# A change to a kernel

A Trainium2 kernel in raw Bass for eight cores. Each change is traced through the code before it is run; then its result is given, and at the end why.

## The inputs

From the reference program:

~~~python
kernel_name = 'mk_recurrent_d1_jaxref_2048_2eecd5'
~~~

The reference program's inputs, by name, type and shape, before any split over the cores:

~~~text
L0_attn_x: float32 [8, 2048, 2048]
L0_attn_cache_k: float32 [2, 4096, 4, 1, 128]
L0_attn_cache_v: float32 [2, 4096, 4, 1, 128]
L0_attn_wqkv: float32 [3072, 2048]
L0_attn_wo: float32 [2048, 2048]
L0_attn_norm_w: float32 [2048]
L0_ffn_w_gate: float32 [8192, 2048]
L0_ffn_w_up: float32 [8192, 2048]
L0_ffn_w_down: float32 [2048, 8192]
L0_ffn_ln_weight: float32 [8192]
~~~

## The kernel

This version passes the check below. Parts that the changes do not touch are left out, as marked.

~~~python
from contextlib import ExitStack
import numpy as np
import ml_dtypes
import concourse.bass as bass
import concourse.mybir as mybir
from concourse.bass_utils import run_bass_kernel_spmd
# ... lines 7 to 12 stand in the diff
AX = mybir.AxisListType
NCORES = 8
S = 2048
D = 2048
DQK = 3072
DI = 8192
HD = 128
NH = 16
NKV = 4
NT = S // 128
# ... lines 23 to 28 stand in the diff
PI1 = float(np.float32(TPI))
# ... lines 30 to 35 left out
NEL = float(D * DI)
# ... lines 37 to 39 left out
def qkv_schedule():
    seq = [("A", 0), ("V", 0), ("B", 0), ("C", 0), ("X", 0), ("mm", 0), ("A", 1), ("V", 1), ("tab",),
# ... lines 42 to 48 left out
        for back, what in ((3, "C"), (3, "X"), (2, "B"), (1, "V"), (0, "A")):
# ... lines 50 to 61 left out
def att_schedule(k):
    seq = [("sc", 0)]
# ... lines 64 to 66 left out
    for hh in range(4 * NH):
# ... lines 68 to 70 left out
        if qb > 0:
            seq += [(what, qb - 1, j) for what, j in slots.get(h, [])]
            if h >= 4:
                first = sum(many[:h - 4])
                seq += [("wo", qb - 1, n // 4, n % 4) for n in range(first, first + many[h - 4])]
            for _ in range(2):
                if k < 128:
                    seq.append(("piece", k))
                    k += 1
        seq.append(("pv", hh))
# ... lines 81 to 87 stand in the diff
BATCH = {}
for _item in QKV + ATT:
    if _item[0] in ("X", "ot"):
# ... lines 91 to 95 left out
NBATCH_QKV = sum(k[0] in ("X", "tp") for k in BATCH)
def fills_before(hh):
    qb, h = divmod(hh, NH)
# ... lines 99 to 104 stand in the diff
        self.n = 0
class Chain:
    def __init__(self, eng, own):
        self.eng, self.own, self.last = eng, own, None
    def wait(self):
        if self.last is not None:
            self.eng.wait_ge(self.last.h, self.last.n)
    def done(self, inst, sem=None):
        sem = sem or self.own
        inst.then_inc(sem.h, 1)
        sem.n += 1
        self.last = sem
SEMS = (
    "dve act c_ident c_neg c_norm c_freq c_tpos red sin tab vset "
# ... lines 119 to 140 stand in the diff
        return nc.dram_tensor(name, shape, dt, kind=kind).ap()
    x_d = dram("x", [S, D], F32, "ExternalInput")
    wqkvT_d = dram("wqkvT", [D, DQK], F32, "ExternalInput")
    woT_d = dram("woT", [D, D], F32, "ExternalInput")
    wg_d = dram("wg", [NB, 128, NF * 512], F32, "ExternalInput")
    wu_d = dram("wu", [NB, 128, NF * 512], F32, "ExternalInput")
    wd_d = dram("wd", [NI, 128, D], F32, "ExternalInput")
# ... lines 148 to 158 left out
    xf_d = dram("xf", [NT, 128, D], BF16, "Internal")
    qT_d = dram("qT", [4, 128, 4, S], BF16, "Internal")
    sA_d = dram("sA", [S, D], BF16, "Internal")
    h_d = dram("h", [NT, 128, DI], BF16, "Internal")
    dw_d = dram("dw", [128, NI, D], F8, "Internal")
# ... lines 164 to 181 stand in the diff
        return stat[name][:, i:i + 1]
    arena = nc.alloc_sbuf_tensor("arena", [128, ARENA // 2], BF16)
    places = {}
    def at(name, off, cols, dt):
        key = (name, off, cols)
        if key not in places:
# ... lines 188 to 193 stand in the diff
        return at("v", VT + t * 1032, 516, BF16).rearrange("p (g n) -> p g n", n=129)[:, :, 0:128]
    def v129(c, g):
        return at("v", VT + c * 1032 + g * 258, 129, BF16)
# ... lines 197 to 203 stand in the diff
        return at("xf", XF + t * 4096 + f * 256, 128, BF16)
# ... lines 205 to 208 left out
    def prob(hh, c, c0, n):
# ... lines 210 to 223 stand in the diff
        return banks[i].ap()[:, c0:c0 + n] if i >= 4 else quad.ap()[:, i * 512 + c0:i * 512 + c0 + n]
# ... lines 225 to 230 left out
    GM = [(g, m) for g in range(3) for m in range(6)]
# ... lines 232 to 254 stand in the diff
        def load_piece(k):
            e.dma_start(wp(k), wsrc(k)).then_inc(s[f"pc_in{k % 2}"].h, 16)
        def load_q(k):
# ... lines 258 to 263 stand in the diff
        e.dma_start(freq, bass.AP(freq_d.tensor, 0, [[0, 128], [1, 64]])).then_inc(s["c_freq"].h, 16)
        e.dma_start(tpos, tpos_d).then_inc(s["c_tpos"].h, 16)
        e.dma_start(neg, neg_d).then_inc(s["c_neg"].h, 16)
# ... lines 267 to 269 left out
        for item in QKV:
# ... lines 271 to 273 left out
            elif item[0] == "X":
                t = item[1]
                e.wait_ge(s["tev"].h, BATCH[item + (1,)] + 1)
                e.dma_start(xf_d[t], at("xft", XF + t * 4096, 2048, BF16)).then_inc(s["xf_st"].h, 16)
            elif item[0] == "tp":
                t, m = UNITS[item[1]]
                ts = GROUPS[GROUP_OF[t]]
                if m < 4 and t == ts[-1]:
# ... lines 282 to 284 left out
                    e.dma_start(qT_d[m][:, :, ts[0] * 128:ts[0] * 128 + n], src).then_inc(
# ... lines 286 to 293 left out
        e.wait_ge(s["mm"].h, len(UNITS))
# ... lines 295 to 297 left out
        for item in ATT:
# ... lines 299 to 302 left out
            elif item[0] == "piece":
                e.wait_ge(s["pc"].h, item[1] + 1)
# ... lines 305 to 312 stand in the diff
                e.wait_ge(s["woe"].h, wo_n + 1)
                e.dma_start(sA_d[t * 128:(t + 1) * 128, o * 512:(o + 1) * 512],
                            at("sas", SAS + (wo_n % 4) * 1024, 512, BF16)).then_inc(s[f"sa_st{wo_n % 4}"].h, 16)
                wo_n += 1
# ... lines 317 to 364 stand in the diff
            e.dma_start(at("hr", HR, DI, BF16), h_d[t]).then_inc(s["hr_in"].h, 16)
            if t > 0:
                finish(e, s, t - 1)
        finish(e, s, NT - 1)
# ... lines 369 to 377 stand in the diff
            i = k % 2
            if k >= 2:
                e.wait_ge(s["osum"].h, k - 1)
                e.dma_start(out_d[((k - 2) // 4) * 128:((k - 2) // 4 + 1) * 128, ((k - 2) % 4) * 512:((k - 2) % 4 + 1) * 512],
                            at("xr", XR + i * 2048, 512, F32)).then_inc(s[f"out_st{i}"].h, 16)
# ... lines 383 to 387 left out
            if k == NT * 4 - 1:
                for z in (k - 1, k):
                    e.wait_ge(s["osum"].h, z + 1)
                    e.dma_start(out_d[t * 128:(t + 1) * 128, (z % 4) * 512:(z % 4 + 1) * 512],
                                at("xr", XR + (z % 2) * 2048, 512, F32)).then_inc(s[f"out_st{z % 2}"].h, 16)
# ... lines 393 to 403 left out
        done = 0
# ... lines 405 to 426 left out
        for nb in range(NB):
# ... lines 428 to 431 left out
    def tensor_program(e, s):
# ... lines 433 to 443 left out
        for item in QKV:
# ... lines 445 to 476 left out
        for item in ATT:
# ... lines 478 to 519 left out
            elif item[0] == "wo":
# ... lines 521 to 526 left out
                else:
                    e.wait_ge(s["woe"].h, max(wo_n - 3, 48))
                    e.wait_ge(s["ex"].h, fills_before(64))
                    dst = wo_n % 4
                e.wait_ge(s["tev"].h, BATCH[("ot", qb, j, 1)] + 1)
                e.wait_ge(s[f"wo_in{k % 2}"].h, (k // 2 + 1) * 32)
                for f in range(NF):
                    mm = e.matmul(bank(dst), at("qof", QOF + j * 4096 + f * 256, 128, BF16),
                                  at("wo", WO + (k % 2) * 16384 + f * 1024, 512, BF16),
                                  start=(f == 0), stop=(f == NF - 1))
                mm.then_inc(s["wom"].h, 1)
                wo_n += 1
                if wo_n == 48:
                    e.wait_ge(s["wsum"].h, 1)
# ... lines 541 to 576 stand in the diff
            if n >= 2:
                e.wait_ge(s["htev"].h, n - 1)
            for i in range(8):
                mm = e.transpose(banks[6 + n % 2].ap().bitcast(BF16)[:, i * 128:(i + 1) * 128],
                                 at("hb", HB + ((b // 2) % 2) * 4096 + ((b % 2) * 8 + i) * 256, 128, BF16), ident)
            mm.then_inc(s["htm"].h, 1)
        for b in range(8):
            turn(0, b)
        for t in range(NT):
            e.wait_ge(s["htev"].h, 8 * (t + 1))
            for half in range(2):
# ... lines 588 to 603 stand in the diff
            c.wait()
            c.done(v.tensor_tensor(tmp, r, r, ALU.mult))
# ... lines 606 to 611 left out
        def tables():
# ... lines 613 to 615 left out
            ki = at("ki", TMP + 4096, 1024, I16)
            r = [at("ared", TMP + 6144 + i * 4096, 1024, F32) for i in range(2)]
            c.wait()
            c.done(v.tensor_tensor(ang.rearrange("p (t n) -> p t n", n=64),
                                   bass.AP(tpos.tensor, 0, [tpos.ap[0], [1, NT], [0, 64]]),
                                   bass.AP(freq.tensor, 0, [freq.ap[0], [0, NT], [1, 64]]), ALU.mult))
            for half in range(2):
                if half == 1:
                    c.wait()
                    c.done(v.tensor_scalar(ang, ang, HPI1, HPI2, ALU.add, ALU.add))
# ... lines 626 to 642 left out
            c.done(v.tensor_scalar_mul(ct, ct, st("c_ax", t)))
            c.done(v.tensor_scalar_mul(stb, stb, st("c_ax", t)))
# ... lines 645 to 650 left out
        for item in QKV:
# ... lines 652 to 656 left out
                c.done(v.tensor_reduce(st("c_min", t), xt(t), axis=AX.X, op=ALU.min))
# ... lines 658 to 661 left out
                c.done(v.tensor_single_scalar(m, st("c_sum", t), 1.0 / D, ALU.mult))
# ... lines 663 to 665 left out
                c.done(v.scalar_tensor_tensor(st("c_t2", t), st("c_ssq", t), 1.0 / D, t1, ALU.mult, ALU.subtract),
                       s["var"])
# ... lines 668 to 676 left out
                c.done(v.scalar_tensor_tensor(t1, st("c_min", t), -1.0, m, ALU.mult, ALU.add))
                c.wait()
                c.done(v.scalar_tensor_tensor(t2, st("c_max", t), m, t1, ALU.subtract, ALU.max))
# ... lines 680 to 684 left out
                c.done(v.tensor_scalar(st("c_sp", t), t2, 127.0, r, ALU.mult, ALU.mult))
                c.wait()
                c.done(v.tensor_scalar(st("c_bp", t), m, st("c_sp", t), -1.0, ALU.mult, ALU.mult), s["spb"])
# ... lines 688 to 701 left out
            elif what == "rope":
# ... lines 703 to 710 left out
                v.wait_ge(s["mm"].h, i + 1)
# ... lines 712 to 723 left out
            elif what == "tp":
# ... lines 725 to 728 left out
                src = tbank(BATCH[item])[:, 0:512].rearrange("p (h n) -> p h n", n=128)
                if m == 4:
                    dst = at("kTall", KT, NKV * S, BF16).rearrange("p (h n) -> p h n", n=S)[:, :, t * 128:(t + 1) * 128]
                else:
# ... lines 733 to 735 left out
                    dst = at("qs", QS + (stores % 2) * 6144, 4 * n, BF16).rearrange("p (h n) -> p h n", n=n)[
# ... lines 737 to 742 stand in the diff
        for item in ATT:
            what = item[0]
            if what == "pv":
                hh = item[1]
                qb, h = divmod(hh, NH)
                for jp in range(2):
# ... lines 749 to 753 left out
                    dst = ob(qb, 2 * jp, 4096).rearrange("p (j n) -> p j n", n=2048)[:, :, h * 128:(h + 1) * 128]
# ... lines 755 to 765 left out
                c.done(v.tensor_scalar(st("o_t2", n), st("o_ssq", n), 1.0 / D, 1e-5, ALU.mult, ALU.add), s["ovar"])
# ... lines 767 to 776 left out
                c.done(v.tensor_scalar(t1, st("o_sp", n), r, 1e-5, ALU.mult, ALU.max))
                c.wait()
                c.done(v.tensor_single_scalar(st("o_ax", n), t1, INV127, ALU.mult))
                c.done(v.reciprocal(t2, t1))
                c.wait()
                c.done(v.tensor_scalar(st("o_sp", n), t2, 127.0, r, ALU.mult, ALU.mult))
# ... lines 783 to 788 left out
            elif what == "ot":
                _, qb, j = item
                if qb > 0 and j == 0:
# ... lines 792 to 797 stand in the diff
# ... lines 798 to 802 left out
                if wo_n == 48:
# ... lines 804 to 809 left out
                    c.done(v.reciprocal(wsc[:, 2:4], wsc[:, 0:2]), s["wsc"])
# ... lines 811 to 869 stand in the diff
        c.done(v.reduce_max(stat["h_mx"], hmx.rearrange("p (t n) -> p t n", n=NB), axis=AX.X))
        c.wait()
        c.done(v.tensor_scalar(t2, stat["h_ss"], 1.0 / DI, 1e-6, ALU.mult, ALU.add), s["hvar"])
        v.wait_ge(s["hrr"].h, 1)
        small_rsqrt(r, t2, t1)
        c.wait()
        c.done(v.tensor_tensor(t1, stat["h_mx"], r, ALU.mult))
# ... lines 877 to 881 left out
        c.done(v.scalar_tensor_tensor(stat["h_sp"], t2, 127.0, r, ALU.mult, ALU.mult))
        c.wait()
        c.done(v.tensor_scalar(stat["h_ad"], t1, INV127, wsc[:, 4:5], ALU.mult, ALU.mult), s["hsp"])
        def turned(t, b):
            n = t * 8 + b
            v.wait_ge(s["htm"].h, n + 1)
            if b == 0 and t >= 2:
                v.wait_ge(s["dm"].h, 2 * (t - 1))
            c.done(v.tensor_copy(at("hfb", HF + (t % 2) * 16384 + b * 2048, 1024, BF16),
                                 banks[6 + n % 2].ap().bitcast(BF16)), s["htev"])
        def quantize(t, q):
            n = t * 4 + q
            if q == 0:
                v.wait_ge(s["hr_in"].h, (t + 1) * 16)
            c.wait()
            c.done(v.tensor_scalar_mul(at("hi", HI, 2048, I16), at("hrq", HR + q * 4096, 2048, BF16), st("h_sp", t)))
            if n >= 2:
                v.wait_ge(s["htm"].h, (n - 1) * 2)
            c.wait()
            c.done(v.tensor_copy(at("hbq", HB + (n % 2) * 4096, 2048, BF16), at("hi", HI, 2048, I16)), s["hb"])
        def combine(t, n):
# ... lines 903 to 905 left out
            v.wait_ge(s["gsil"].h, k + 1)
            v.wait_ge(s[f"sa_in{i}"].h, (k // 2 + 1) * 16)
            c.done(v.tensor_tensor(go, go, sa, ALU.mult))
# ... lines 909 to 915 stand in the diff
# ... lines 916 to 932 left out
    def scalar_program(a, s):
        c = Chain(a, s["act"])
# ... lines 935 to 940 stand in the diff
# ... lines 941 to 953 left out
            elif what == "tab":
                for half in range(2):
                    a.wait_ge(s["red"].h, half + 1)
# ... lines 957 to 980 left out
        a.wait_ge(s["mm"].h, len(UNITS))
# ... lines 982 to 984 left out
        for item in ATT:
            what = item[0]
            if what == "sc":
# ... lines 988 to 991 left out
                for fill in range(2 * qb + 2):
# ... lines 993 to 997 left out
                    else:
                        for half in range(2):
                            cc = (fill - 2 * qb) * 2 + half
                            w = 512 - cc * 128
                            c.done(a.activation(prob(hh, 4 * qb + cc, cc * 128, w),
                                                bank((n % 2) * 2 + half, cc * 128, w), ACT.Exp, scale=SCALE),
# ... lines 1004 to 1009 stand in the diff
                a.wait_ge(s["pve"].h, 32 * (qb + 1))
                c.wait()
                c.done(a.activation(at("sq", SQ, D, BF16), ob(qb, j), ACT.Square, accum_out=st("o_ssq", n)), s["osq"])
                a.wait_ge(s["ovar"].h, n + 1)
# ... lines 1014 to 1065 stand in the diff
        c.done(a.activation(stat["h_r"], stat["h_r"], ACT.Exp, scale=-0.5), s["hrr"])
        a.wait_ge(s["hsp"].h, 1)
        for t in range(NT):
            for n in range(4):
                k = t * 4 + n
                a.wait_ge(s["dm"].h, 2 * t + n // 2 + 1)
# ... lines 1072 to 1114 left out
~~~

## The check

Each version is built for the chip and then run in the instruction-level simulator with its race detector on. The run must end, and the outputs must be finite and agree with the reference within bounds. A version can fail by a data race, a semaphore race, a deadlock, NaN or inf, wrong values, a read of memory that it has not written, or a refusal by the build. The simulator fills memory that was never written with NaN and refuses most reads of bytes that still belong to an earlier tile.

## Change 1, to the kernel above

~~~diff
--- before.py
+++ after.py
@@ -7,6 +7,7 @@
 F32 = mybir.dt.float32
 BF16 = mybir.dt.bfloat16
 I16 = mybir.dt.int16
+F16 = mybir.dt.float16
 F8 = mybir.dt.float8e4
 ALU = mybir.AluOpType
 ACT = mybir.ActivationFunctionType
@@ -23,6 +24,7 @@
 NF = D // 128
 NI = DI // 128
 NB = DI // 512
+NQD = NB * 8
 INV127 = float(np.float32(1.0) / np.float32(127.0))
 SCALE = float(np.float32(1.0) / np.sqrt(np.float64(HD)).astype(np.float32))
 TPI = 2 * np.pi
@@ -81,7 +83,9 @@
     seq += [("piece", i) for i in range(k, 128)]
     seq += [("onA", 3, 0), ("onA", 3, 1), ("onB", 3, 0), ("ot", 3, 0), ("onA", 3, 2), ("onB", 3, 1), ("ot", 3, 1),
             ("onA", 3, 3), ("onB", 3, 2), ("ot", 3, 2), ("onB", 3, 3), ("ot", 3, 3)]
-    seq += [("wo", 3, n // 4, n % 4) for n in range(16)]
+    for n in range(16):
+        seq += [("wo", 3, n // 4, n % 4), ("first", n)]
+    seq += [("sums", p) for p in range(4)]
     return seq
 QKV, NPQ = qkv_schedule()
 ATT = att_schedule(NPQ)
@@ -99,6 +103,27 @@
     return sum(NH * (2 * b + 2) for b in range(qb)) + h * (2 * qb + 2)
 def unit_evictions(i):
     return sum(UNITS[n][1] < 5 for n in range(i + 1)), sum(UNITS[n][1] == 5 for n in range(i + 1))
+MADE = {}
+for _q in range(NQD + 1):
+    _names = [("P1", _q), ("P2", _q)] if _q < NQD else []
+    _names += [("P4", _q - 1), ("P3", _q - 1)] if _q > 0 else []
+    _names += [("P6", _q), ("P5", _q), ("P7", _q)] if _q < NQD else []
+    for _n in _names:
+        MADE[_n] = len(MADE) + 1
+def quad_pieces(q):
+    nb, p = divmod(q, 8)
+    out = [("w", nb + 1, i // 4, i % 4) for i in (2 * p, 2 * p + 1)] if nb + 1 < NB else []
+    if q < 56:
+        out += [("s", i) for i in range(q * 128 // 56, (q + 1) * 128 // 56)]
+    elif 57 <= q < 120:
+        out += [("d", i) for i in range((q - 57) * 128 // 63, (q - 56) * 128 // 63)]
+    return out
+FIRST = [("w", 0, i // 4, i % 4) for i in range(16)]
+PIECES = FIRST + [p for q in range(NQD) for p in quad_pieces(q)]
+PNO = {p: n for n, p in enumerate(PIECES)}
+CNO = {p: n for n, p in enumerate(p for p in PIECES if p[0] != "s")}
+def pieces_done(n):
+    return sum(p[0] != "s" for p in PIECES[:n]), sum(p[0] == "s" for p in PIECES[:n])
 class Sem:
     def __init__(self, handle):
         self.h = handle
@@ -119,22 +144,24 @@
     "x_in0 x_in1 xs var rr spb xi xb tmm tev xf_st wq_in0 wq_in1 mm evq evv rot qs_st0 qs_st1 "
     "pc_in0 pc_in1 pc qh_in0 qh_in1 qh_in2 scm ex pvm pve osq ovar orr oxi oq wo_in0 wo_in1 wom woe "
     "sa_st0 sa_st1 sa_st2 sa_st3 wsum wtm wsc "
-    "xf_in fp_in0 fp_in1 fp_in2 fp_in3 ci tern gm um silu hprod hsq hln h_st0 h_st1 h_st2 h_st3 lnw_in0 lnw_in1 "
-    "dsum dtm dwsc d8 d8_st0 d8_st1 "
-    "hvar hrr hsp dw_in0 dw_in1 dw_in2 dw_in3 dw_in4 dw_in5 dw_in6 dw_in7 hr_in hb htm htev dm gsil "
+    "xa_in0 xa_in1 xa_in2 xa_in3 xa_in4 xa_in5 xa_in6 xa_in7 asum fp_in0 fp_in1 fp_in2 fp_in3 ci tern t1 t2 t3 t4 "
+    "prod cp1 cp2 cp3 si0 si1 g0 u1 u0 hprod hsq hln h_st0 h_st1 h_st2 lnw_in0 lnw_in1 "
+    "dsum dtot dtm dwsc d8 d8_st0 d8_st1 "
+    "hvar hrr hsp dw_in0 dw_in1 dw_in2 dw_in3 dw_in4 dw_in5 dw_in6 dw_in7 dw_in8 hr_in hb htm htev dm gsil "
     "xr_in0 xr_in1 sa_in0 sa_in1 osum out_st0 out_st1"
 ).split()
 KT, VT, WP = 0, 16384, 32896
 XF, WQ, XT, XI, XB, QS, RT, RQ, CT, ST = 49280, 114816, 147584, 163968, 168064, 172160, 184448, 188544, 191616, 195712
 TMP = 131200
-PR, QH, OB, QOF, WO, OI, QO, SQ, SAS, NRM = 49280, 82048, 94336, 127104, 143488, 176256, 180352, 184448, 188544, 192640
-X2 = [t * 4096 for t in range(8)] + [49280 + t * 4096 for t in range(8)]
-TW = [82048, 98432, 114816, 131200]
-FP = [WP, WP + 8192, 147584, 155776]
-D8, CI, SG, HS, LNW, HSQ = 163968, 196736, 188544, 190592, 194688, 168064
-DW = [82048, 98432, 0, 16384, 49280, 65664, 114816, 131200]
-HF, HR, HI, HB, XR, SA, GO = 147584, WP, 180352, 184448, 192640, 196736, 198784
-ARENA = 204928
+PR, QH, OB, QOF, WO, OI, QO, SQ, SAS, NRM = 49280, 82048, 94336, 127104, 143488, 176256, 180352, 184448, 188544, 200704
+XA = [49280 + p * 14336 for p in range(3)] + [94336 + p * 14336 for p in range(5)]
+WB = [0, 166016]
+FP = [WP, WP + 4096, WP + 8192, WP + 12288]
+HS, SG0, D8, CI, SB, LNW, SG1 = 28672, 31744, 92288, 194688, 198784, 204928, 206976
+DWO = [f * 2048 for f in range(14)] + [XA[i // 7] + (i % 7) * 2048 for i in range(50)]
+HF, HR, HI, HB, XR, SA, GO = 153728, WP, 194688, 186496, 198784, 202880, 204928
+ARENA = 208064
+EARLY = 204928
 def build_program():
     nc = bass.Bass("TRN2", target_bir_lowering=False)
     def dram(name, shape, dt, kind):
@@ -164,18 +191,13 @@
     def small(name, cols, dt=F32):
         return nc.alloc_sbuf_tensor(name, [128, cols], dt).ap()
     ident = small("ident", 128, BF16)
-    neg = small("neg", 128, BF16)
     onesq = small("onesq", 128)
-    freq = small("freq", 64)
-    tpos = small("tpos", NT)
-    names = ("c_sum c_ssq c_max c_min c_m c_t1 c_t2 c_r c_ax c_sp c_bp c_ag c_au "
-             "o_ssq o_r o_ax o_sp o_t1 o_t2 h_ss h_mx h_r h_ax h_sp h_t1 h_t2 h_ad").split()
+    names = "c_ax c_ag c_au o_ssq o_r o_ax o_sp o_t1 o_t2 h_ss h_mx h_r h_ax h_sp h_t1 h_t2 h_ad".split()
     stat = {n: small(n, NT) for n in names}
     o_inv = small("o_inv", 4)
     hss = small("hss", NT * NB)
     hmx = small("hmx", NT * NB)
-    wacc = small("wacc", 128)
-    dacc = small("dacc", 64)
+    dacc = small("dacc", 128)
     wtot = small("wtot", 4)
     wsc = small("wsc", 8)
     def st(name, i):
@@ -188,6 +210,12 @@
             a = arena.ap()[:, off // 2:off // 2 + cols * (4 if dt == F32 else 1 if dt == F8 else 2) // 2]
             places[key] = a if dt == BF16 else a.bitcast(dt)
         return places[key]
+    for i, n in enumerate("c_sum c_ssq c_max c_min c_m c_t1 c_t2 c_r c_sp c_bp".split()):
+        stat[n] = at(n, EARLY + i * 64, NT, F32)
+    tpos = at("tpos", EARLY + 640, NT, F32)
+    freq = at("freq", EARLY + 704, 64, F32)
+    neg = at("neg", EARLY + 960, 128, BF16)
+    wacc = at("wacc", EARLY + 1216, 128, F32)
     def kT(g, c):
         return at("kT", KT + (g * S + c * 128) * 2, 128, BF16)
     def vdst(t):
@@ -197,7 +225,7 @@
     def wp(k):
         return at("wp", WP + (k % 2) * 8192, 2048, F32)
     def fp(k):
-        return at("fp", FP[k % 4], 2048, F32)
+        return at("fp", FP[k % 4], 1024, F32)
     def xt(t):
         return at("xt", XT + (t % 2) * 8192, 2048, F32)
     def xf(t, f):
@@ -210,14 +238,19 @@
         return at("pr", PR + (hh % 2) * 16384 + c * 1024 + c0 * 2, n, BF16)
     def ob(qb, j, n=2048):
         return at("ob", OB + (qb % 2) * 16384 + j * 4096, n, BF16)
-    def x2(t, f):
-        return at("x2", X2[t] + f * 256, 128, BF16)
-    def tw(nb, w, f):
-        return at("tw", TW[(nb % 2) * 2 + w] + f * 1024, 512, BF16)
+    def xa(p, i, f=0, n=128):
+        return at("xa", XA[p] + i * 2048 + f * 256, n, BF16 if i < 3 else F16)
+    def wb(nb, i, f=0, n=512):
+        return at("wb", WB[nb % 2] + i * 4096 + f * 512, n, F8)
     def hs(k):
-        return at("hs", HS + (k % 4) * 1024, 512, BF16)
+        return at("hs", HS + (k % 3) * 1024, 512, BF16)
+    def sb(i):
+        return at("sb", SB + i * 2048, 512, F32)
+    def unit(k):
+        q, i = divmod(k, 2)
+        return q // 8, 2 * (q % 8) + 1 - i
     def dw(f, n):
-        return at("dw", DW[f // 8] + (f % 8) * 2048 + n * 512, 512, F8)
+        return at("dw", DWO[f] + n * 512, 512, F8)
     banks = [nc.alloc_psum_tensor(f"bank{i}", [128, 512], F32) if i >= 4 else None for i in range(8)]
     quad = nc.alloc_psum_tensor("quad", [128, 2048], F32)
     def bank(i, c0=0, n=512):
@@ -232,23 +265,11 @@
     def wsrc(k):
         w, i = divmod(k, 64)
         return (wg_d, wu_d)[w][i // 4][:, (i % 4) * 2048:(i % 4 + 1) * 2048]
-    def next_pieces(nb, t):
-        out = []
-        if t % 2 == 1 and nb + 1 < NB:
-            out.append(("w", nb + 1, t // 8, (t // 2) % 4))
-        if t % 2 == 0:
-            out.append(("s", nb * 8 + t // 2) if nb < 8 else ("d", (nb - 8) * 8 + t // 2))
-        return out
-    FIRST = [("w", 0, w, q) for w in range(2) for q in range(4)]
-    PIECES = FIRST + [p for nb in range(NB) for t in range(NT) for p in next_pieces(nb, t)]
-    PNO = {p: n for n, p in enumerate(PIECES)}
-    CNO = {p: n for n, p in enumerate(p for p in PIECES if p[0] != "s")}
     def psrc(p):
         if p[0] == "w":
-            return (wg_d, wu_d)[p[2]][p[1]][:, p[3] * 2048:(p[3] + 1) * 2048]
-        return wd_d[p[1]]
-    def pieces_done(n):
-        return sum(p[0] != "s" for p in PIECES[:n]), sum(p[0] == "s" for p in PIECES[:n])
+            _, nb, j, r = p
+            return (wg_d, wu_d)[r % 2][nb][:, ((r // 2) * 4 + j) * 1024:((r // 2) * 4 + j + 1) * 1024]
+        return wd_d[p[1] // 2][:, (p[1] % 2) * 1024:(p[1] % 2 + 1) * 1024]
     def sync_program(e, s):
         def load_x(t):
             e.dma_start(xt(t), x_d[t * 128:(t + 1) * 128, :]).then_inc(s[f"x_in{t % 2}"].h, 16)
@@ -258,6 +279,21 @@
             qb, hg = divmod(k, 4)
             dst = at("qh", QH + (k % 3) * 4096, 2048, BF16).rearrange("p (h n) -> p h n", n=512)
             e.dma_start(dst, qT_d[hg][:, :, qb * 512:(qb + 1) * 512]).then_inc(s[f"qh_in{k % 3}"].h, 16)
+        def load_fp(n):
+            if n >= 4:
+                cis, sums = pieces_done(n - 3)
+                e.wait_ge(s["ci"].h, cis)
+                if sums:
+                    e.wait_ge(s["dsum"].h, sums)
+            e.dma_start(fp(n), psrc(PIECES[n])).then_inc(s[f"fp_in{n % 4}"].h, 16)
+        def load_xa(p):
+            for dst, src in ((xa(p, 0, 0, 2048), xf_d[2 * p]), (xa(p, 2, 0, 1024), xf_d[2 * p + 1][:, 1024:2048]),
+                             (at("a21", XA[p] + 6 * 2048, 1024, BF16), xf_d[2 * p + 1][:, 0:1024])):
+                e.dma_start(dst, src).then_inc(s[f"xa_in{p}"].h, 16)
+        def load_dw(g):
+            f0, f1 = (0, 14) if g == 0 else (7 * g + 7, min(7 * g + 14, NI))
+            e.dma_start(at("dwg", DWO[f0], (f1 - f0) * D, F8).rearrange("p (f n) -> p f n", n=D),
+                        dw_d[:, f0:f1, :]).then_inc(s[f"dw_in{g}"].h, 16)
         load_x(0)
         load_x(1)
         e.dma_start(ident, ident_d).then_inc(s["c_ident"].h, 16)
@@ -305,8 +341,8 @@
                 if item[1] + 2 < 128:
                     load_piece(item[1] + 2)
                 elif item[1] == 127:
-                    for n in range(2):
-                        e.dma_start(fp(n), psrc(PIECES[n])).then_inc(s[f"fp_in{n}"].h, 16)
+                    for n in range(4):
+                        load_fp(n)
             elif item[0] == "wo":
                 _, qb, o, j = item
                 t = qb * 4 + j
@@ -317,48 +353,43 @@
                 if item[1:] == (3, 0, 0):
                     e.wait_ge(s["pvm"].h, 128)
                     e.wait_ge(s["pve"].h, 128)
-                    for t2 in range(NT):
-                        e.dma_start(at("x2t", X2[t2], 2048, BF16), xf_d[t2]).then_inc(s["xf_in"].h, 16)
+                    for p in range(4):
+                        load_xa(p)
+            elif item[0] == "first" and item[1] + 4 < 16:
+                load_fp(item[1] + 4)
+        for n in range(16, 20):
+            load_fp(n)
         e.wait_ge(s["wom"].h, 64)
-        def load_fp(n):
-            if n >= 4:
-                cis, sums = pieces_done(n - 3)
-                e.wait_ge(s["ci"].h, max(cis, 1))
-                if sums:
-                    e.wait_ge(s["dsum"].h, sums)
-            e.dma_start(fp(n), psrc(PIECES[n])).then_inc(s[f"fp_in{n % 4}"].h, 16)
-        for n in range(2, len(FIRST) + 2):
-            load_fp(n)
-        n = len(FIRST) + 2
-        for nb in range(NB):
-            for t in range(NT):
-                for p in next_pieces(nb, t):
+        for p in range(4, 8):
+            load_xa(p)
+        n = 20
+        for q in range(NQD + 2):
+            if q >= 2:
+                store_h(e, s, 2 * q - 4)
+                store_h(e, s, 2 * q - 3)
+            if q < NQD:
+                for p in quad_pieces(q):
                     if n < len(PIECES):
                         load_fp(n)
                         n += 1
-                k = nb * NT + t
-                if k >= 1:
-                    store_h(e, s, k - 1)
-                if t % 2 == 1 and nb >= 8:
-                    f = (nb - 8) * 8 + t // 2
-                    e.wait_ge(s["d8"].h, f + 1)
-                    e.dma_start(dw_d[:, f, :], at("d8", D8 + (f % 2) * 2048, 2048, F8)).then_inc(
-                        s[f"d8_st{f % 2}"].h, 16)
-        store_h(e, s, NB * NT - 1)
-        for i in range(2):
-            e.wait_ge(s[f"d8_st{i}"].h, 32 * 16)
-        for g in range(8):
-            if g < 2:
-                e.wait_ge(s["um"].h, (NB - 1) * NT)
-                e.wait_ge(s["gm"].h, (NB - 1) * NT)
-            else:
-                e.wait_ge(s["um"].h, NB * NT)
-            e.dma_start(at("dwg", DW[g], 16384, F8).rearrange("p (f n) -> p f n", n=D),
-                        dw_d[:, g * 8:(g + 1) * 8, :]).then_inc(s[f"dw_in{g}"].h, 16)
+                for p in quad_pieces(q):
+                    if p[0] == "d":
+                        i = p[1]
+                        e.wait_ge(s["d8"].h, i + 1)
+                        e.dma_start(dw_d[:, i // 2, (i % 2) * 1024:(i % 2 + 1) * 1024],
+                                    at("d8", D8 + (i % 2) * 1024, 1024, F8)).then_inc(s[f"d8_st{i % 2}"].h, 16)
+            if q == 120:
+                for i in range(2):
+                    e.wait_ge(s[f"d8_st{i}"].h, 64 * 16)
+            if 120 <= q <= NQD:
+                e.wait_ge(s["prod"].h, MADE[("P3", q - 1)])
+                load_dw(q - 120)
+        for i in range(3):
+            e.wait_ge(s[f"h_st{i}"].h, (NB * NT - i + 2) // 3 * 16)
         for i in range(4):
-            e.wait_ge(s[f"h_st{i}"].h, NB * NT // 4 * 16)
             e.wait_ge(s[f"sa_st{i}"].h, 16 * 16)
         e.wait_ge(s["ci"].h, len(CNO))
+        e.wait_ge(s["hsq"].h, NB * NT)
         for t in range(NT):
             if t > 0:
                 e.wait_ge(s["hb"].h, 4 * t)
@@ -369,9 +400,9 @@
         for i in range(2):
             e.wait_ge(s[f"out_st{i}"].h, NT * 2 * 16)
     def store_h(e, s, k):
-        nb, t = divmod(k, NT)
+        nb, t = unit(k)
         e.wait_ge(s["hln"].h, k + 1)
-        e.dma_start(h_d[t][:, nb * 512:(nb + 1) * 512], hs(k)).then_inc(s[f"h_st{k % 4}"].h, 16)
+        e.dma_start(h_d[t][:, nb * 512:(nb + 1) * 512], hs(k)).then_inc(s[f"h_st{k % 3}"].h, 16)
     def finish(e, s, t):
         for n in range(4):
             k = t * 4 + n
@@ -541,36 +572,57 @@
                     e.wait_ge(s["woe"].h, 48)
                     e.matmul(bank(6, 0, 2), onesq, wtot[:, 0:2], start=True, stop=True).then_inc(s["wtm"].h, 1)
         e.wait_ge(s["woe"].h, 64)
-        e.wait_ge(s["wsc"].h, 1)
         e.wait_ge(s["tev"].h, NBATCH)
-        e.wait_ge(s["xf_in"].h, NT * 16)
-        for nb in range(NB):
-            for t in range(NT):
-                k = nb * NT + t
-                gi, ui = (2 * k) % 8, (2 * k + 1) % 8
-                if t == 0:
-                    e.wait_ge(s["tern"].h, tern_before(nb, 0))
-                if k >= 4:
-                    e.wait_ge(s["silu"].h, k - 3)
-                for f in range(NF):
-                    mm = e.matmul(bank(gi), x2(t, f), tw(nb, 0, f), start=(f == 0), stop=(f == NF - 1))
-                mm.then_inc(s["gm"].h, 1)
-                if t == 0:
-                    e.wait_ge(s["tern"].h, tern_before(nb, 1))
-                if k >= 4:
-                    e.wait_ge(s["hprod"].h, k - 3)
-                for f in range(NF):
-                    mm = e.matmul(bank(ui), x2(t, f), tw(nb, 1, f), start=(f == 0), stop=(f == NF - 1))
-                mm.then_inc(s["um"].h, 1)
-                if k == 8 * NT:
-                    e.wait_ge(s["dsum"].h, 65)
-                    e.wait_ge(s["silu"].h, k - 2)
-                    e.wait_ge(s["hprod"].h, k - 2)
-                    e.matmul(bank((2 * k + 2) % 8, 0, 1), onesq, wtot[:, 2:3], start=True, stop=True).then_inc(
-                        s["dtm"].h, 1)
-                    e.wait_ge(s["dwsc"].h, 1)
-        e.wait_ge(s["silu"].h, NB * NT)
+        def product(name, q, dst, a, b, start):
+            nb, p = divmod(q, 8)
+            for f in range(8):
+                mm = e.matmul(bank(dst), xa(p, a, f), wb(nb, b, f), start=(start and f == 0), stop=(f == 7),
+                              skip_group_check=not start)
+            mm.then_inc(s["prod"].h, 1)
+        for q in range(NQD + 1):
+            nb, p = divmod(q, 8)
+            x, y, w = q % 2, 2 + q % 2, 4 + q % 2
+            if q < NQD:
+                if nb == 0:
+                    e.wait_ge(s[f"xa_in{p}"].h, 48)
+                    e.wait_ge(s["asum"].h, 4 * p + 4)
+                if p == 0:
+                    e.wait_ge(s["tern"].h, 16 * (nb + 1))
+                if q >= 2:
+                    e.wait_ge(s["si1"].h, q - 1)
+                product("P1", q, x, 0, 0, True)
+                if q >= 2:
+                    e.wait_ge(s["si0"].h, q - 1)
+                product("P2", q, y, 1, 1, True)
+            if q > 0:
+                if q % 8 == 1:
+                    e.wait_ge(s["t4"].h, 4 * ((q - 1) // 8 + 1))
+                e.wait_ge(s["cp3"].h, q)
+                product("P4", q - 1, 1 - x, 2, 6, False)
+                e.wait_ge(s["u1"].h, q)
+                product("P3", q - 1, 4 + (q - 1) % 2, 6, 2, False)
+            if q < NQD:
+                if p == 0:
+                    e.wait_ge(s["t2"].h, 4 * (nb + 1))
+                e.wait_ge(s["cp1"].h, q + 1)
+                product("P6", q, x, 4, 4, False)
+                if p == 0:
+                    e.wait_ge(s["t1"].h, 4 * (nb + 1))
+                if q >= 2:
+                    e.wait_ge(s["hprod"].h, 2 * q - 2)
+                product("P5", q, w, 3, 3, True)
+                if p == 0:
+                    e.wait_ge(s["t3"].h, 4 * (nb + 1))
+                e.wait_ge(s["cp2"].h, q + 1)
+                product("P7", q, x, 5, 5, False)
+            if q == 56:
+                e.wait_ge(s["dtot"].h, 1)
+                e.matmul(bank(6, 0, 1), onesq, wtot[:, 2:3], start=True, stop=True).then_inc(s["dtm"].h, 1)
+        e.wait_ge(s["si1"].h, NQD)
+        e.wait_ge(s["si0"].h, NQD)
         e.wait_ge(s["hprod"].h, NB * NT)
+        e.wait_ge(s["hsq"].h, NB * NT)
+        e.wait_ge(s["dwsc"].h, 1)
         def turn(t, b):
             n = t * 8 + b
             e.wait_ge(s["hb"].h, t * 4 + b // 2 + 1)
@@ -588,16 +640,14 @@
                 if t > 0:
                     e.wait_ge(s["gsil"].h, (t - 1) * 4 + half * 2 + 2)
                 for f in range(NI):
-                    if t == 0 and half == 0 and f % 8 == 0:
-                        e.wait_ge(s[f"dw_in{f // 8}"].h, 16)
+                    if t == 0 and half == 0 and f in (0, 14, 21, 28, 35, 42, 49, 56, 63):
+                        e.wait_ge(s[f"dw_in{max(f // 7 - 1, 0)}"].h, 16)
                     for n in range(2):
                         mm = e.matmul(bank(half * 2 + n), at("hf", HF + (t % 2) * 16384 + f * 256, 128, BF16),
                                       dw(f, half * 2 + n), start=(f == 0), stop=(f == NI - 1))
                     if t + 1 < NT and f % 16 == 15:
                         turn(t + 1, half * 4 + f // 16)
                 mm.then_inc(s["dm"].h, 1)
-    def tern_before(nb, w):
-        return CNO[("w", nb, w, 3)] + 1 - sum(p[0] == "d" for p in PIECES[:PNO[("w", nb, w, 3)]])
     def vector_program(v, s):
         c = Chain(v, s["dve"])
         def small_rsqrt(r, x, tmp):
@@ -737,6 +787,37 @@
                         :, :, (t - ts[0]) * 128:(t - ts[0] + 1) * 128]
                     stores += t == ts[-1]
                 c.done(v.tensor_copy(dst, src), s["tev"])
+        def clip(p):
+            n = CNO[p]
+            v.wait_ge(s["ci"].h, n + 1)
+            src = at("ci", CI + (n % 2) * 2048, 1024, I16)
+            if p[0] == "w":
+                _, nb, j, r = p
+                if nb >= 2 and j + r == 0:
+                    v.wait_ge(s["prod"].h, MADE[("P3", 8 * nb - 9)])
+                dst, sem = wb(nb, (0, 5, 1, 2)[r], 2 * j, 1024), s["tern"]
+            else:
+                i = p[1]
+                if i >= 2:
+                    v.wait_ge(s[f"d8_st{i % 2}"].h, (i // 2) * 16)
+                dst, sem = at("d8", D8 + (i % 2) * 1024, 1024, F8), s["d8"]
+            c.wait()
+            c.done(v.tensor_scalar(dst, src, 1.0, -1.0, ALU.min, ALU.max, saturate=False), sem)
+        def differ(sem, nb, j, out, a, b):
+            c.wait()
+            c.done(v.tensor_tensor(wb(nb, out, 2 * j, 1024), wb(nb, a, 2 * j, 1024), wb(nb, b, 2 * j, 1024),
+                                   ALU.subtract, saturate=False), s[sem])
+        def sums(p):
+            a11, a12, a22 = (xa(p, i, 0, 1024) for i in range(3))
+            s1, s2, s3, s4 = (xa(p, i, 0, 1024) for i in range(3, 7))
+            a21 = at("a21", XA[p] + 6 * 2048, 1024, BF16)
+            v.wait_ge(s[f"xa_in{p}"].h, 48)
+            c.done(v.tensor_tensor(s1, a21, a22, ALU.add), s["asum"])
+            c.done(v.tensor_tensor(s3, a11, a21, ALU.subtract), s["asum"])
+            c.wait()
+            c.done(v.tensor_tensor(s2, s1, a11, ALU.subtract), s["asum"])
+            c.wait()
+            c.done(v.tensor_tensor(s4, a12, s2, ALU.subtract), s["asum"])
         v.wait_ge(s["xf_st"].h, NT * 16)
         v.wait_ge(s["mm"].h, len(UNITS))
         wo_n = 0
@@ -792,6 +873,17 @@
                     v.wait_ge(s["wom"].h, 16 * qb)
                 for half in range(2):
                     evict(BATCH[item + (half,)], at("qofh", QOF + j * 4096 + half * 2048, 1024, BF16), 1024)
+            elif what == "first":
+                j, r = divmod(item[1], 4)
+                clip(FIRST[item[1]])
+                if r == 1:
+                    differ("t1", 0, j, 3, 5, 0)
+                elif r == 3:
+                    differ("t2", 0, j, 4, 2, 3)
+                    differ("t3", 0, j, 5, 2, 5)
+                    differ("t4", 0, j, 6, 1, 4)
+            elif what == "sums":
+                sums(item[1])
             elif what == "wo":
                 _, qb, o, j = item
                 v.wait_ge(s["wom"].h, wo_n + 1)
@@ -811,59 +903,72 @@
                     c.done(v.tensor_scalar_mul(stat["c_ag"], stat["c_ax"], wsc[:, 0:1]))
                     c.done(v.tensor_scalar_mul(stat["c_au"], stat["c_ax"], wsc[:, 1:2]))
                     c.wait()
-        def clip(p):
-            n = CNO[p]
-            v.wait_ge(s["ci"].h, n + 1)
-            src = at("ci", CI + (n % 2) * 4096, 2048, I16)
-            if p[0] == "w":
-                _, nb, w, q = p
-                if nb >= 2:
-                    v.wait_ge(s["um" if w else "gm"].h, (nb - 1) * NT)
-                c.done(v.tensor_scalar(at("twq", TW[(nb % 2) * 2 + w] + q * 4096, 2048, BF16), src, 1.0, -1.0,
-                                       ALU.min, ALU.max), s["tern"])
-            else:
-                f = p[1]
-                if f >= 2:
-                    v.wait_ge(s[f"d8_st{f % 2}"].h, (f // 2) * 16)
-                c.done(v.tensor_scalar(at("d8", D8 + (f % 2) * 2048, 2048, F8), src, 1.0, -1.0,
-                                       ALU.min, ALU.max, saturate=False), s["d8"])
         def weigh(k):
-            nb, t = divmod(k, NT)
+            nb, t = unit(k)
+            if k % 16 == 0:
+                v.wait_ge(s[f"lnw_in{nb % 2}"].h, (nb // 2 + 1) * 16)
             v.wait_ge(s["hsq"].h, k + 1)
+            c.wait()
             c.done(v.tensor_tensor(hs(k), hs(k), at("lnw", LNW + (nb % 2) * 1024, 512, BF16), ALU.mult), s["hln"])
             c.wait()
             c.done(v.reduce_max(hmx[:, t * NB + nb:t * NB + nb + 1], hs(k), axis=AX.X, apply_absolute_value=True))
+        def times(k, up, sg):
+            if k >= 3:
+                v.wait_ge(s[f"h_st{k % 3}"].h, (k // 3) * 16)
+            c.wait()
+            c.done(v.scalar_tensor_tensor(hs(k), up, st("c_au", unit(k)[1]), sg, ALU.mult, ALU.mult), s["hprod"])
         for i in range(4):
             v.wait_ge(s[f"sa_st{i}"].h, 16 * 16)
         v.wait_ge(s["wom"].h, 64)
-        for p in FIRST:
-            clip(p)
-        for nb in range(NB):
-            for t in range(NT):
-                k = nb * NT + t
-                v.wait_ge(s["um"].h, k + 1)
-                v.wait_ge(s["silu"].h, k + 1)
-                if k >= 4:
-                    v.wait_ge(s[f"h_st{k % 4}"].h, (k // 4) * 16)
-                c.wait()
-                c.done(v.scalar_tensor_tensor(hs(k), bank((2 * k + 1) % 8), st("c_au", t),
-                                              at("sg", SG + (k % 2) * 1024, 512, BF16), ALU.mult, ALU.mult), s["hprod"])
-                if t == 0:
-                    v.wait_ge(s[f"lnw_in{nb % 2}"].h, (nb // 2 + 1) * 16)
-                if k >= 1:
-                    weigh(k - 1)
-                if k == 8 * NT - 1:
-                    v.wait_ge(s["dsum"].h, 64)
-                    c.done(v.reduce_sum(wtot[:, 2:3], dacc, axis=AX.X), s["dsum"])
-                if k == 8 * NT:
-                    v.wait_ge(s["dtm"].h, 1)
-                    c.done(v.tensor_scalar(wsc[:, 4:5], bank((2 * k + 2) % 8, 0, 1), 1.0 / NEL, 1e-5, ALU.mult, ALU.max))
-                    c.wait()
-                    c.done(v.reciprocal(wsc[:, 5:6], wsc[:, 4:5]), s["dwsc"])
-                for p in next_pieces(nb, t):
-                    if p[0] != "s":
-                        clip(p)
-        weigh(NB * NT - 1)
+        for q in range(NQD + 2):
+            nb, p = divmod(q, 8)
+            if 1 <= q <= NQD:
+                v.wait_ge(s["cp3"].h, q)
+                v.wait_ge(s["prod"].h, MADE[("P7", q - 1)])
+                c.wait()
+                c.done(v.tensor_tensor(sb(2), bank(4 + (q - 1) % 2), sb(2), ALU.add), s["u1"])
+            if q >= 2:
+                weigh(2 * q - 4)
+                weigh(2 * q - 3)
+            if p % 2 == 0 and 2 <= q <= NQD - 8:
+                wnb, j = nb + (p > 0), (p // 2 - 1) % 4
+                differ("t3", wnb, j, 5, 2, 5)
+                differ("t4", wnb, j, 6, 1, 4)
+            if q < NQD:
+                y = bank(2 + q % 2)
+                v.wait_ge(s["prod"].h, MADE[("P2", q)])
+                v.wait_ge(s["cp1"].h, q + 1)
+                c.wait()
+                c.done(v.tensor_tensor(y, y, sb(0), ALU.add), s["g0"])
+            if 1 <= q <= NQD:
+                v.wait_ge(s["si1"].h, q)
+                times(2 * q - 2, sb(2), at("sg1", SG1, 512, BF16))
+                w = bank(4 + (q - 1) % 2)
+                v.wait_ge(s["prod"].h, MADE[("P3", q - 1)])
+                v.wait_ge(s["cp2"].h, q)
+                c.wait()
+                c.done(v.tensor_tensor(w, w, sb(1), ALU.add), s["u0"])
+                v.wait_ge(s["si0"].h, q)
+                times(2 * q - 1, w, at("sg0", SG0, 512, BF16))
+            if q < NQD:
+                for z in quad_pieces(q):
+                    if z[0] != "s":
+                        clip(z)
+                if nb + 1 < NB:
+                    if p % 2 == 0:
+                        differ("t1", nb + 1, p // 2, 3, 5, 0)
+                    else:
+                        differ("t2", nb + 1, p // 2, 4, 2, 3)
+            if q < 4:
+                sums(q + 4)
+            if q == 56:
+                v.wait_ge(s["dsum"].h, 128)
+                c.done(v.reduce_sum(wtot[:, 2:3], dacc, axis=AX.X), s["dtot"])
+                v.wait_ge(s["dtm"].h, 1)
+                c.wait()
+                c.done(v.tensor_scalar(wsc[:, 4:5], bank(6, 0, 1), 1.0 / NEL, 1e-5, ALU.mult, ALU.max))
+                c.wait()
+                c.done(v.reciprocal(wsc[:, 5:6], wsc[:, 4:5]), s["dwsc"])
         r, t1, t2 = stat["h_r"], stat["h_t1"], stat["h_t2"]
         c.wait()
         c.done(v.reduce_sum(stat["h_ss"], hss.rearrange("p (t n) -> p t n", n=NB), axis=AX.X))
@@ -909,7 +1014,7 @@
             v.wait_ge(s[f"xr_in{i}"].h, (k // 2 + 1) * 16)
             c.wait()
             c.done(v.tensor_tensor(xr, xr, go, ALU.add), s["osum"])
-        v.wait_ge(s["um"].h, NB * NT)
+        v.wait_ge(s["prod"].h, len(MADE))
         for q in range(4):
             quantize(0, q)
             turned(0, 2 * q)
@@ -935,6 +1040,21 @@
         def sum_piece(k):
             a.wait_ge(s[f"pc_in{k % 2}"].h, (k // 2 + 1) * 16)
             c.done(a.activation(wp(k), wp(k), ACT.Abs, accum_out=wacc[:, k:k + 1]), s["pc"])
+        def round_piece(p):
+            n, k = PNO[p], CNO[p]
+            a.wait_ge(s[f"fp_in{n % 4}"].h, (n // 4 + 1) * 16)
+            if k >= 2:
+                prior = [x for x, z in CNO.items() if z < k - 1]
+                nw = sum(x[0] == "w" for x in prior)
+                a.wait_ge(s["tern"].h, nw)
+                if k - 1 - nw:
+                    a.wait_ge(s["d8"].h, k - 1 - nw)
+            sc = wsc[:, 5:6] if p[0] == "d" else wsc[:, 2 + p[3] % 2:3 + p[3] % 2]
+            c.done(a.activation(at("ci", CI + (k % 2) * 2048, 1024, I16), fp(n), ACT.Copy, scale=sc), s["ci"])
+        def sum_down(p):
+            n = PNO[p]
+            a.wait_ge(s[f"fp_in{n % 4}"].h, (n // 4 + 1) * 16)
+            c.done(a.activation(fp(n), fp(n), ACT.Abs, accum_out=dacc[:, p[1]:p[1] + 1]), s["dsum"])
         for item in QKV:
             what = item[0]
             if what == "A":
@@ -1004,6 +1124,10 @@
                                    s["ex"] if half else None)
             elif what == "piece":
                 sum_piece(item[1])
+            elif what == "first":
+                if item[1] == 0:
+                    a.wait_ge(s["wsc"].h, 1)
+                round_piece(FIRST[item[1]])
             elif what == "onA":
                 _, qb, j = item
                 n = qb * 4 + j
@@ -1014,52 +1138,52 @@
                 c.done(a.activation(st("o_r", n), st("o_t2", n), ACT.Ln))
                 c.wait()
                 c.done(a.activation(st("o_r", n), st("o_r", n), ACT.Exp, scale=-0.5), s["orr"])
-        def round_piece(p):
-            n, k = PNO[p], CNO[p]
-            a.wait_ge(s[f"fp_in{n % 4}"].h, (n // 4 + 1) * 16)
-            if k >= 2:
-                m = k - 1
-                prior = [x for x, z in CNO.items() if z < m]
-                nw = sum(x[0] == "w" for x in prior)
-                a.wait_ge(s["tern"].h, nw)
-                if m - nw:
-                    a.wait_ge(s["d8"].h, m - nw)
-            sc = wsc[:, 5:6] if p[0] == "d" else wsc[:, 2 + p[2]:3 + p[2]]
-            c.done(a.activation(at("ci", CI + (k % 2) * 4096, 2048, I16), fp(n), ACT.Copy, scale=sc), s["ci"])
-        def sum_down(p):
-            n = PNO[p]
-            a.wait_ge(s[f"fp_in{n % 4}"].h, (n // 4 + 1) * 16)
-            c.done(a.activation(fp(n), fp(n), ACT.Abs, accum_out=dacc[:, p[1]:p[1] + 1]), s["dsum"])
         def square(k):
-            nb, t = divmod(k, NT)
+            nb, t = unit(k)
             a.wait_ge(s["hprod"].h, k + 1)
             c.wait()
-            c.done(a.activation(at("hsqd", HSQ, 512, BF16), hs(k), ACT.Square,
-                                accum_out=hss[:, t * NB + nb:t * NB + nb + 1]), s["hsq"])
-        a.wait_ge(s["wsc"].h, 1)
-        for p in FIRST:
-            round_piece(p)
+            c.done(a.activation(bank(7), hs(k), ACT.Square, accum_out=hss[:, t * NB + nb:t * NB + nb + 1]), s["hsq"])
+        def copy(i, q, name, free, n):
+            a.wait_ge(s["prod"].h, MADE[(name, q)])
+            if n > 0:
+                a.wait_ge(s[free].h, n)
+            c.done(a.activation(sb(i), bank(q % 2), ACT.Copy), s[f"cp{i + 1}"])
+        def silu(i, q, src):
+            c.done(a.activation(at("sg", (SG0, SG1)[i], 512, BF16), src, ACT.Silu,
+                                scale=st("c_ag", 2 * (q % 8) + i)), s[f"si{i}"])
+        def pieces(q, half):
+            z = quad_pieces(q)
+            for p in z[:2] if half == 0 else z[2:]:
+                if p[0] == "s":
+                    sum_down(p)
+                else:
+                    if p == ("d", 0):
+                        a.wait_ge(s["dwsc"].h, 1)
+                    round_piece(p)
         a.wait_ge(s["wom"].h, 64)
         for i in range(4):
             a.wait_ge(s[f"sa_st{i}"].h, 16 * 16)
-        for nb in range(NB):
-            for t in range(NT):
-                k = nb * NT + t
-                a.wait_ge(s["gm"].h, k + 1)
-                if k >= 2:
-                    a.wait_ge(s["hprod"].h, k - 1)
-                c.done(a.activation(at("sg", SG + (k % 2) * 1024, 512, BF16), bank((2 * k) % 8), ACT.Silu,
-                                    scale=st("c_ag", t)), s["silu"])
-                if k >= 1:
-                    square(k - 1)
-                for p in next_pieces(nb, t):
-                    if p[0] == "s":
-                        sum_down(p)
-                    else:
-                        if p == ("d", 0):
-                            a.wait_ge(s["dwsc"].h, 1)
-                        round_piece(p)
-        square(NB * NT - 1)
+        for q in range(NQD + 1):
+            if q < NQD:
+                copy(0, q, "P1", "g0", q)
+            if q >= 1:
+                a.wait_ge(s["prod"].h, MADE[("P4", q - 1)])
+                if q >= 2:
+                    a.wait_ge(s["hprod"].h, 2 * q - 3)
+                silu(1, q - 1, bank((q - 1) % 2))
+            if q < NQD:
+                pieces(q, 0)
+                copy(1, q, "P6", "u0", q)
+                a.wait_ge(s["g0"].h, q + 1)
+                if q >= 1:
+                    a.wait_ge(s["hprod"].h, 2 * q)
+                silu(0, q, bank(2 + q % 2))
+            if q >= 1:
+                square(2 * q - 2)
+                square(2 * q - 1)
+            if q < NQD:
+                pieces(q, 1)
+                copy(2, q, "P7", "hprod", 2 * q - 1)
         a.wait_ge(s["hvar"].h, 1)
         c.done(a.activation(stat["h_r"], stat["h_t2"], ACT.Ln))
         c.wait()
~~~

### Trace

1. Hunks in order.
- F16 and `NQD = 128` are added; ATT gains `("first", n)` after each last-quarter `wo`, plus four `sums`.
- `MADE`, `quad_pieces`, `PIECES`, `PNO` and `CNO` move to module level, with half-size pieces.
- Semaphores: `gm um silu xf_in h_st3` leave; `xa_in*`, `asum`, `prod`, `cp*`, `si*`, `g0`, `u0`, `u1`, `t1..t4`, `dtot` and `dw_in8` come.
- The arena map is redrawn: XA, WB, FP, SB, SG0/SG1, DWO, `ARENA = 208064`, `EARLY = 204928`.
- `neg`, `freq`, `tpos`, `wacc` and ten `c_*` statistics stop being `small(...)` tensors and become `at(...)` views of the arena.
- Sync: `load_fp`, `load_xa`, `load_dw`, a loop over q.
- Tensor: seven products per pair of token tiles in banks 0 to 5, with the total in bank 6.
- Vector: `clip`, `differ`, `sums`, `times`, a new loop.
- Scalar: `copy`, `silu`, `pieces`; the square goes to bank 7.

2. Space. Named small tensors: 256 + 512 + 17·64 + 16 + 1024 + 1024 + 512 + 16 + 32 = 4480 bytes. With 208064 that is 212544. The Trainium skill's SBUF page gives about 208 KiB usable after the DMA scratch, which is 212992. The printed allocations fit by a few hundred bytes.

3. Map. WB0 is 0..28672, HS ..31744, SG0 ..32768, FP 32896..49280, XA 49280..92288, D8 ..94336, XA ..166016, WB1 ..194688, CI ..198784, SB ..204928, LNW ..206976, SG1 ..208000. The main-loop buffers are disjoint. EARLY spans 204928..206656 and shares bytes with LNW and SG1, which are later users.

4. Does the algebra hold? Slots 3, 4, 5, 6 of `wb` become b12−b11, b22−t1, b22−b12 and b21−t2. Slots 3..6 of `xa` become s1, s2, s3, s4, with a21 read before s4 replaces it. Bank x collects P1, P6, P7, then P4 with its sign already turned; w collects P5, then P3. `u1` gives U3+P5 and `u0` gives U2+P5+P3. This is Winograd's form, and values up to 508 are exact in fp16.

5. PSUM reuse. At q=2, P1 waits `si1 >= 1`, the silu that read bank 0 for q=0. P5 waits `hprod >= 2`, the end of both uses for q=0. P4 waits `cp3`, and P3 waits `u1`. At q=127 the same counts apply, two pairs behind for P1 and P5. Vector writes into w only after P3, so no later product accumulates onto vector data before a `start=True`.

6. Can the loops lock? At q=56 vector waits `dtm`. Tensor reaches that matmul after P7(56), which needs `cp2 >= 57`; scalar needs `u0 >= 56`, already raised in vector's q=56 trip. `times(2q-1)` needs store 2q−4, at the front of sync's trip q, and `weigh(2q-4)` precedes it on vector. A third `d` piece in a trip waits for a store that sync issues once `ci` has counted the trip's pieces, and scalar needs only the clip two pieces back. No cycle appears.

7. WB reuse: `clip` with `j + r == 0` waits `MADE[("P3", 8*nb-9)]`. For nb=2 that is P3 of q=7, the last reader of WB0. `differ` for t3 and t4 of j=3 falls at p=0 of the same nb, and tensor waits `t3 >= 4*(nb+1)` before P7.

8. XA loading: three DMAs of 16 make the awaited 48. Parts 0..3 go out after `woe >= 49` and `pvm`, `pve` 128, when the even OB slot and PR are finished with. Parts 4..7 wait `wom >= 64`.

9. Who reads the moved names? `tpos = at("tpos", EARLY + 640, NT, F32)` and `freq = at("freq", EARLY + 704, 64, F32)` are filled by `e.dma_start(tpos, tpos_d)` and its freq neighbour, at arena bytes 205568 and 205632. The reader in `tables()` is printed and unchanged: `bass.AP(tpos.tensor, 0, [tpos.ap[0], [1, NT], [0, 64]])` and `bass.AP(freq.tensor, 0, [freq.ap[0], [0, NT], [1, 64]])`.

10. Is offset 0 still right? An AP is a tensor, an offset and step/count pairs. Before, each name was its own allocation, so offset 0 was its first element. Now `at` returns `arena.ap()[:, off // 2:...]` bitcast, so the tensor behind it is the arena and the position lies in the view's offset, which the hand-built AP discards. Both operands then start at arena byte 0: 16 floats as tpos and 64 floats as freq, 256 bytes.

11. Has anything written bytes 0..255 by then? They are KT, written only by the `m == 4` eviction of a `tp` item. The schedule begins `A0 V0 B0 C0 X0 mm0 A1 V1 tab`, so `tab` precedes any `tp`, and vector runs in that order. XF, WQ, XT, XI, XB and QS start at 49280 or above, and early WP pieces at 32896. WB0 comes at the end of attention. The bytes are unwritten.

12. Could the bitcast rebase its handle to the view's address? No printed line does so; `at` slices a single arena allocation. If the handle kept bf16 while `ap[0]` counts fp32, the partition step would not be one row, a different failure. The other reading is a clean access to unwritten bytes.

13. The LNW load on the other queue lies in left-out lines, so its wait against the last readers of `neg` and `wacc` cannot be read. It comes after `tab` in any case.

14. Weighing. The product loop, its banks and its weights close. The fault in steps 9 to 11 is met on every schedule, at the first rotary-table instruction: it multiplies never-written memory instead of positions and frequencies. The forecast is a read of unwritten memory; a rebasing bitcast is the remaining chance of a pass.

Verdict before the run: it reads memory that it has not written, or goes out of bounds (chance of passing: 10 in 100).

### Result

The version read memory that it had not written, or went out of bounds.

~~~text
RuntimeError: Attempt to read data for sbuf tensor arena (id: 31) accessed memory that's uninitialized
~~~

## Trying a fix

Steps 9 to 11 found this fault: the message's tensor `arena` is what `tpos.tensor` and `freq.tensor` now name, and offset 0 drops EARLY + 640 and EARLY + 704. The repair must read both through their views; slices do so without knowing how a bitcast counts its offset.

~~~diff
--- before.py
+++ after.py
@@ -667,7 +667,6 @@
             r = [at("ared", TMP + 6144 + i * 4096, 1024, F32) for i in range(2)]
             c.wait()
-            c.done(v.tensor_tensor(ang.rearrange("p (t n) -> p t n", n=64),
-                                   bass.AP(tpos.tensor, 0, [tpos.ap[0], [1, NT], [0, 64]]),
-                                   bass.AP(freq.tensor, 0, [freq.ap[0], [0, NT], [1, 64]]), ALU.mult))
+            for row in range(NT):
+                c.done(v.tensor_scalar_mul(ang[:, row * 64:(row + 1) * 64], freq, tpos[:, row:row + 1]))
             for half in range(2):
                 if half == 1:
~~~

Sixteen multiplies fill disjoint 64-column strips of `ang` with the same fp32 products, and `tpos` and `freq` keep their arena positions. The chain counts each one, so a later `c.wait()` covers all. No space is added. The risk is a second fault behind the first: a left-out reader of `neg` built with offset 0, or the left-out LNW load. The product loop closes on paper, so a pass is the likelier end. Chance of passing: 72 in 100.

The patched version passed the check.

The run confirms that reading `tpos` and `freq` through their own views closes the fault; the patched version was not run on a chip. The patch cures it and gives up no part of the change, only the single broadcast multiply, which becomes sixteen instructions. No other printed `bass.AP` is built on a moved name. Whether left-out lines hold one cannot be read, but the pass met no such fault.

## Why change 1 failed

The deciding rule comes from the code and the check: an AP starts at the offset given to it, whatever view lent it its tensor, and the checker refuses a vector instruction's read of bytes never written. Before the change `tpos` and `freq` were allocations of their own, so a literal 0 was their first element. By the code a chip would be harmed too (not run): it would build the rotary angles from whatever lies at arena byte 0.

The trace in hindsight. The forecast was right. Steps 9 to 11 decided it: the moved names, the kept offset 0, and KT unwritten at `tab`. Step 3 is false in one point: EARLY ends at 206656, below SG1's start at 206976, so of the two it shares bytes with LNW alone; the forecast does not rest on this. Step 1 says that `MADE` and `quad_pieces` move to module level, but both are new; only `PIECES`, `PNO`, `CNO`, `FIRST` and `pieces_done` move. Nothing later turns on it.

The failure and the pass together speak against the first doubt of step 12, that the bitcast rebases its handle to the view's address. The patch removes both hand-built parts, the partition step and the offset, at once. The dropped offset follows from the printed `at` alone. The pass bears out, on the simulator, the closings of steps 2 and 4 to 8. Step 13 rested on left-out lines, and the pass found no fault there. Step 11 relied on the printed start of the schedule and on printed writers only.

To carry over. When a tensor of its own becomes a view into a larger arena, search for every hand-built `bass.AP(name.tensor, 0, ...)` on that name, since the literal offset 0 then points at the arena's start and not at the view.
